# A change to a kernel

A Trainium2 kernel in raw Bass. Each change is traced through the code before it is run; then its result is given, and at the end why.

## The inputs

From the reference program:

~~~python
kernel_name = 'mk_seq_preln_d1_jaxref_r8_d4a0fb'
~~~

The reference program's inputs, by name, type and shape:

~~~text
L0_attn_x: float32 [2, 1024, 128]
L0_attn_Wq: float32 [512, 128]
L0_attn_Wk: float32 [512, 128]
L0_attn_Wv: float32 [1024, 128]
L0_attn_Wg: float32 [1024, 128]
L0_attn_Wo: float32 [128, 1024]
L0_attn_gn_weight: float32 [1024]
L0_attn_gn_bias: float32 [1024]
L0_ffn_centroids: float32 [8, 128]
L0_ffn_ln_g: float32 [8, 128]
L0_ffn_ln_b: float32 [8, 128]
L0_ffn_W1: float32 [8, 128, 512]
L0_ffn_b1: float32 [8, 512]
L0_ffn_W2: float32 [8, 512, 128]
L0_ffn_b2: float32 [8, 128]
~~~

## The kernel

This version passes the check below. Parts that the changes do not touch are left out, as marked.

~~~python
from contextlib import ExitStack
import numpy as np
import concourse.bass as bass
from concourse import mybir
F32 = mybir.dt.float32
F32R = mybir.dt.float32r
I32 = mybir.dt.int32
U32 = mybir.dt.uint32
ALU = mybir.AluOpType
ACT = mybir.ActivationFunctionType
AX = mybir.AxisListType
ds = bass.ds
P = 128
B, T, HID = 2, 1024, 128
H, D, V = 8, 64, 128
NC = T // P
HP = H // 2
E, F = 8, 512
FC = F // P
EPS = 1e-5
NTOK = B * T
NT = NTOK // P
SLOTS = NT + E - 1
SLOTW = 24
QT = NT
RING = 4
LEAD = RING + 1
LAG = LEAD + 1
_at = 0
def _col(n):
    global _at
    _at += n
    return slice(_at - n, _at)
C_ID = _col(P)
C_COS = _col(NC * D)
C_SIN = _col(NC * D)
C_GV = _col(H)
C_EPS = _col(H)
C_GCV = _col(HP * V)
C_MASK = _col(H * P)
C_PART = _col(1)
C_PAD = _col(1)
C_TRI = _col(P)
C_IOTA = _col(P)
C_SLOT = _col(SLOTW)
C_FIRST = _col(E)
C_STEP = _col(NT)
C_TOK = _col(NT)
C_ONES = _col(P)
C_ALL = _at
# ... lines 51 to 79 left out
def preln_retention_moe_kernel(nc, x_in, wqkvg_in, wo_in, gn_in, cen_in, lng_in, lnb_in,
                               w1_in, b1_in, w2_in, b2_in, const_in, out):
    ctx = ExitStack()
    with ctx:
        def sb(name, shape, dt=F32):
            return ctx.enter_context(nc.sbuf_tensor(name, shape, dt))
        def sem(name):
            return ctx.enter_context(nc.semaphore(name))
        payload = nc.dram_tensor("payload", (NTOK, 2 * HID), F32, kind="Internal").ap()
# ... lines 89 to 98 left out
        w1 = sb("w1", [P, E * F])
        w2 = sb("w2", [P, E, FC, HID])
        b2_rep = sb("b2_rep", [P, E * HID])
        b1 = sb("b1", [P, E * FC])
        xn = sb("xn", [P, B, HID])
        xT_hi = sb("xT_hi", [P, B, P], F32R)
# ... lines 105 to 132 left out
        bankA, bankB, bankC, bankD = [ctx.enter_context(nc.psum_tensor(f"bank{c}", [P, 512], F32)) for c in "ABCD"]
        ring = [bankA, bankD, bankB, bankC]
        bankU = [[ctx.enter_context(nc.psum_tensor(f"bankU{b}{par}", [P, 512], F32)) for par in range(2)] for b in range(B)]
        route = sb("route", [P, 128])
        best, first, rank, tile_f, row_f = [route[:, 2 * k:2 * k + 2] for k in range(5)]
        eq, chosen, before, placed = [route[:, 16 + 16 * k:32 + 16 * k].rearrange("p (b e) -> p b e", b=B) for k in range(4)]
# ... lines 139 to 155 left out
        erow = sgf[:, 0:1024].rearrange("p (r n) -> p r n", r=RING)
        eout = sgf[:, 1024:1536].rearrange("p (r n) -> p r n", r=RING)
        resid = sgf[:, 1536:2048].rearrange("p (r n) -> p r n", r=RING)
        exT = sgf[:, 2048:2048 + 2 * P].rearrange("p (a t) -> p a t", a=2)
        hidT = sgf[:, 2560:3584].rearrange("p (a c t) -> p a c t", a=2, c=FC)
        w1_cur = sb("w1_cur", [P, 2, F])
        w2_cur = sb("w2_cur", [P, RING, F])
        b1_cur = sb("b1_cur", [P, RING, FC])
        ident = cst[:, C_ID]
        cos_t = cst[:, C_COS].rearrange("p (n d) -> p n d", d=D)
        sin_t = cst[:, C_SIN].rearrange("p (n d) -> p n d", d=D)
        mask_t = cst[:, C_MASK].rearrange("p (a n) -> p a n", a=2)
        x_in_sem = [sem(f"x_in_sem{i}") for i in range(2)]
        id_in = sem("id_in")
        c_in = [sem(f"c_in{i}") for i in range(2)]
        w_in = [sem(f"w_in{i}") for i in range(3)]
        small_in = sem("small_in")
        wo_in_sem = sem("wo_in_sem")
        w1_in_sem = sem("w1_in_sem")
        w2_in_sem = sem("w2_in_sem")
        b_in = [sem("b1_in_sem"), sem("b2_in_sem")]
        w_hi_done, w_lo_done = sem("w_hi_done"), sem("w_lo_done")
        x_var, x_rstd, x_nb = sem("x_var"), sem("x_rstd"), sem("x_nb")
        xn_done = sem("xn_done")
        xT_mm, xT_hi_done, xT_lo_done = sem("xT_mm"), sem("xT_hi_done"), sem("xT_lo_done")
        g_mm, sg_done = sem("g_mm"), sem("sg_done")
        qk_mm, rot_mul, rot_add = sem("qk_mm"), sem("rot_mul"), sem("rot_add")
        v_mm, v_done = sem("v_mm"), sem("v_done")
        qkT_mm, qkT_done = sem("qkT_mm"), sem("qkT_done")
        sc_mm, sc_done = sem("sc_mm"), sem("sc_done")
        u_mm, u_var, u_rstd, z_done = sem("u_mm"), sem("u_var"), sem("u_rstd"), sem("z_done")
        kg_done, decayed, st_mm, st_done = sem("kg_done"), sem("decayed"), sem("st_mm"), sem("st_done")
        zT_mm, za_done, y_done, y_dve = sem("zT_mm"), sem("za_done"), sem("y_done"), sem("y_dve")
        wo_mm, x2_done = sem("wo_mm"), sem("x2_done")
        z_var, z_rstd, z_nb, z2_done, rn_done, rs_done = (sem(n) for n in ("z_var", "z_rstd", "z_nb", "z2_done", "rn_done", "rs_done"))
        z2T_mm, z2T_done, lg_mm, lg_done = sem("z2T_mm"), sem("z2T_done"), sem("lg_mm"), sem("lg_done")
        pay_out = sem("pay_out")
        dve = sem("dve_chain")
        pool_init, pool_chain = sem("pool_init"), sem("pool_chain")
        chosen_done, rank_mm, rank_read, one_done, ids_mm, ids_add = (
            sem(n) for n in ("chosen_done", "rank_mm", "rank_read", "one_done", "ids_mm", "ids_add"))
        columns_done, plan_done, table_done = sem("columns_done"), sem("plan_done"), sem("table_done")
        row_placed = sem("row_placed")
        e_in = [sem(f"e_in{i}") for i in range(RING)]
        e_out = [sem(f"e_out{i}") for i in range(RING)]
        totals_mm, slots_mm = sem("totals_mm"), sem("slots_mm")
        ezT_mm, exT_done, w1_done, w2_done, h_mm, hid_done = (
            sem(n) for n in ("ezT_mm", "exT_done", "w1_done", "w2_done", "h_mm", "hid_done"))
        y_mm, eo_done, resid_done = (sem(n) for n in ("y_mm", "eo_done", "resid_done"))
        block = ctx.enter_context(nc.Block())
        @block.sync
        def _(sp):
            x_rows = x_in.rearrange("b (n p) d -> p b n d", p=P)
            for b in range(B):
                sp.dma_start(x_all[:, b, 0:2, :], x_rows[:, b, 0:2, :]).then_inc(x_in_sem[0], 16)
            sp.dma_start(cst[:, C_ID], const_in[:, C_ID]).then_inc(id_in, 16)
            for i in range(3):
                sp.dma_start(w_raw[:, 1024 * i:1024 * i + 1024], wqkvg_in[:, 1024 * i:1024 * i + 1024]).then_inc(w_in[i], 16)
            sp.dma_start(cst[:, P:C_GCV.start], const_in[:, P:C_GCV.start]).then_inc(c_in[0], 16)
            for b in range(B):
                sp.dma_start(x_all[:, b, 2:NC, :], x_rows[:, b, 2:NC, :]).then_inc(x_in_sem[1], 16)
            sp.dma_start(cst[:, C_GCV.start:C_ALL], const_in[:, C_GCV.start:C_ALL]).then_inc(c_in[1], 16)
            sp.dma_start(gn[:, :, :], gn_in).then_inc(small_in, 16)
            sp.dma_start(cen[:, :], cen_in).then_inc(small_in, 16)
            sp.dma_start(lng[:, :], lng_in).then_inc(small_in, 16)
            sp.dma_start(lnb[:, :], lnb_in).then_inc(small_in, 16)
            sp.dma_start(wo[:, :, :], wo_in).then_inc(wo_in_sem, 16)
            sp.dma_start(w1[:, :], w1_in).then_inc(w1_in_sem, 16)
            sp.dma_start(w2[:, :, :, :], w2_in).then_inc(w2_in_sem, 16)
            sp.dma_start(b1[:, :], b1_in).then_inc(b_in[0], 16)
            sp.dma_start(b2_rep[:, :], b2_in.partition_broadcast(P)).then_inc(b_in[1], 16)
            def store_rows(n):
                sp.wait_ge(rn_done, n)
                sp.wait_ge(rs_done, n)
                sp.dma_start(payload.rearrange("(b n p) c -> p b n c", b=B, p=P)[:, :, ds(n - 1, 1), :]
                             .rearrange("p b a c -> p b (a c)"), rows[:, :, :]).then_inc(pay_out, 16)
            with sp.Fori(1, NC + 1) as n:
                store_rows(n)
        @block.gpsimd
        def _(pool):
            chain = {"base": 0, "n": 0}
            def link(ins):
                chain["n"] += 1
                ins.then_inc(pool_chain, 1)
                pool.wait_ge(pool_chain, chain["base"] + chain["n"])
            pool.memset(half_row[:, :], -0.5).then_inc(pool_init, 1)
            pool.memset(zero_u[:, :], 0).then_inc(pool_init, 1)
            pool.memset(table[:, :, :], 0).then_inc(pool_init, 1)
            pool.wait_ge(pool_init, 3)
            def rstd(out_ap, in_ap):
                return pool.tensor_tensor(out_ap, in_ap, half_row[:, 0:in_ap.shape[1]], ALU.pow)
            def rstd_heads(n, b):
                pool.wait_ge(u_var, 2 * n + b + 1)
                link(rstd(rs_u[:, b, :], ve_u[:, b, :]))
                pool.tensor_tensor(nb_u[:, b, :], mean_u[:, b, :], rs_u[:, b, :], ALU.mult).then_inc(u_rstd, 1)
            def decay_state(n, b):
                pool.wait_ge(u_mm, 2 * n + b + 1)
                pool.tensor_tensor(state[:, b, :], state[:, b, :], cst[:, C_GCV], ALU.mult).then_inc(decayed, 1)
            def rotate(n, i):
                pool.wait_ge(rot_mul, 4 * n + i + 1)
                pool.tensor_tensor(rot[:, i, :], rot[:, i, :], rot_sin[:, i % 2, :], ALU.add).then_inc(rot_add, 1)
            def gate(n, j):
                pool.wait_ge(za_done, 4 * n + j + 1)
                y = yT[:, 2 * j:2 * j + 2, :].rearrange("p h n -> p (h n)")
                pool.tensor_tensor(y, y, sg[:, ds(n % 2, 1), 2 * j:2 * j + 2, :].rearrange("p a h n -> p (a h n)"),
                                   ALU.mult).then_inc(y_done, 1)
            def weigh_keys(n, b):
                pool.wait_ge(rot_add, 4 * n + 2 * b + 2)
                pool.tensor_tensor(kg[:, b, :].rearrange("p (h d) -> p h d", h=H),
                                   rot[:, 2 * b + 1, :].rearrange("p (h d) -> p h d", h=H),
                                   cst[:, C_GV].unsqueeze(2).broadcast_to([P, H, D]), ALU.mult).then_inc(kg_done, 1)
            def step(n, prev2, prev, cur, next1, next2):
# ... lines 268 to 278 left out
                if cur:
                    rstd_heads(n, 0)
                    if prev and next1:
                        decay_state(n, 0)
                        decay_state(n, 1)
# ... lines 284 to 300 left out
            def rstd_x(i, c):
                pool.wait_ge(x_var, i + 1)
                link(rstd(rs_x[:, c], ve_x[:, c]))
                pool.tensor_tensor(nb_x[:, c], mean_x[:, c], rs_x[:, c], ALU.mult).then_inc(x_nb, 1)
# ... lines 305 to 323 left out
            def place(t, slot):
                pool.tensor_tensor(at[:, slot, :], table[:, ds(t, 1), :].rearrange("p a w -> p (a w)"), zero_u[:, :],
                                   ALU.add).then_inc(row_placed, 1)
            def gather(j, slot):
                pool.indirect_dma_start(out=erow[:, j, :], out_offset=None, in_=payload,
                                        in_offset=bass.IndirectOffsetOnAxis(ap=at[:, slot, 1:2], axis=0),
                                        bounds_check=last_token, oob_is_err=False).then_inc(e_in[j], 16)
            def scatter(j):
                pool.indirect_dma_start(out=out.rearrange("b t d -> (b t) d"), in_=eout[:, j, :], in_offset=None,
                                        out_offset=bass.IndirectOffsetOnAxis(ap=at[:, (j + 1) % RING, 0:1], axis=0),
                                        bounds_check=last_token, oob_is_err=False).then_inc(e_out[j], 16)
            def tile(k, j, turn, has_prev2, has_gather):
                if has_gather:
                    pool.wait_ge(resid_done, k + 1)
                    pool.wait_ge(ezT_mm, k + 2)
                if has_prev2:
                    pool.wait_ge(eo_done, k - 1)
                if not (isinstance(turn, int) and turn == 0):
                    if j > 0:
                        pool.wait_ge(e_out[j - 1], 16 * turn)
                    if j == RING - 1:
                        pool.wait_ge(e_out[j], 16 * turn)
                pool.wait_ge(row_placed, k + LEAD)
                place(k + LEAD, j)
                if has_gather:
                    gather(j, (j - 1) % RING)
                if has_prev2:
                    scatter((j - 2) % RING)
# ... lines 352 to 360 left out
            for j in range(RING):
                tile(j, j, 0, j > 1, True)
            with pool.Fori(1, (SLOTS - 7) // RING) as m:
                for j in range(RING):
                    tile(m * RING + j, j, m, True, True)
            for k in range(SLOTS - 7, SLOTS):
                tile(k, k % RING, k // RING, True, k + 4 < SLOTS)
            pool.wait_ge(eo_done, SLOTS - 1)
            pool.wait_ge(e_out[(SLOTS - 5) % RING], 16 * len(range((SLOTS - 5) % RING, SLOTS - 4, RING)))
            pool.wait_ge(row_placed, SLOTS + LEAD)
            place(SLOTS + LEAD, SLOTS % RING)
            scatter((SLOTS - 2) % RING)
            pool.wait_ge(eo_done, SLOTS)
            pool.wait_ge(row_placed, SLOTS + LEAD + 1)
            scatter((SLOTS - 1) % RING)
            for j in range(RING):
                pool.wait_ge(e_out[j], 16 * len(range(j, SLOTS, RING)))
        @block.scalar
        def _(act):
            def normalise_x(n):
                if isinstance(n, int) and n == 0:
                    act.wait_ge(x_nb, 1)
                else:
                    act.wait_ge(xT_mm, n)
                for b in range(B):
                    a = act.activation(xn[:, b, :], x_all[:, b, ds(n, 1), :].rearrange("p a d -> p (a d)"), ACT.Identity,
                                       scale=rs_x[:, ds(n * B + b, 1)], bias=nb_x[:, ds(n * B + b, 1)])
                a.then_inc(xn_done, 1)
            def x_high(n):
                act.wait_ge(xT_mm, n + 1)
                act.activation(xT_hi[:, :, :].rearrange("p b t -> p (b t)"), bankU[0][1][:, 0:B * P], ACT.Copy).then_inc(xT_hi_done, 1)
            def normalise_heads(n, b):
                act.wait_ge(u_rstd, 2 * n + b + 1)
                for h in range(H):
                    a = act.activation(z[:, b, h * V:(h + 1) * V], bankU[b][h % 2][:, (h // 2) * V:(h // 2 + 1) * V], ACT.Identity,
                                       scale=rs_u[:, b, h:h + 1], bias=nb_u[:, b, h:h + 1])
                a.then_inc(z_done, 1)
            def open_gate(n, prev2):
                for j in range(4):
                    act.wait_ge(g_mm, 4 * n + j + 1)
                    if prev2:
                        act.wait_ge(y_done, 4 * n - 7 + j)
                    act.activation(sg[:, ds(n % 2, 1), 2 * j:2 * j + 2, :].rearrange("p a h n -> p (a h n)"),
                                   ring[j][:, :], ACT.Silu).then_inc(sg_done, 1)
            def weigh_heads(n, j):
                act.wait_ge(zT_mm, 4 * n + 1 + j)
                for h in (2 * j, 2 * j + 1):
                    a = act.activation(yT[:, h, :], bankU[j // 2][j % 2][:, (h % 2) * 256:(h % 2) * 256 + 256], ACT.Identity,
                                       scale=gn[:, 0, h:h + 1], bias=gn[:, 1, h:h + 1])
                a.then_inc(za_done, 1)
            def copy_z2(n, bank):
                act.wait_ge(z2T_mm, n + 1)
                act.activation(z2T[:, :, :].rearrange("p b t -> p (b t)"), bank[:, 0:B * P], ACT.Copy).then_inc(z2T_done, 1)
            def copy_logits(n, bank):
                act.wait_ge(lg_mm, n + 1)
                act.activation(logit[:, :, :].rearrange("p b e -> p (b e)"), bank[:, 256:256 + B * E], ACT.Copy).then_inc(lg_done, 1)
            def copy_v(n):
                for i in range(4):
                    act.wait_ge(v_mm, 4 * n + i + 1)
                    act.activation(v_sb[:, i // 2, 512 * (i % 2):512 * (i % 2) + 512], ring[i][:, :], ACT.Copy).then_inc(v_done, 1)
            def copy_qk(n):
                for i in range(4):
                    act.wait_ge(qkT_mm, 4 * n + i + 1)
                    act.activation(qkT[:, i, :], ring[i][:, :], ACT.Copy).then_inc(qkT_done, 1)
            def step(n, prev2, prev, cur, next1, next2):
                if prev:
                    for j in range(4):
                        weigh_heads(n - 1, j)
                        if j == 1 and not cur:
                            copy_logits(n - 2, bankB)
                if next1:
# ... lines 432 to 436 left out
                if next1:
                    copy_v(n + 1)
                if prev and next1:
                    copy_z2(n - 1, bankU[0][0])
                if next2:
                    x_high(n + 2)
                if next1:
                    copy_qk(n + 1)
                if prev and next1:
                    copy_logits(n - 1, bankU[0][0])
                if cur:
                    normalise_heads(n, 1)
                if not next1:
                    copy_z2(n - 1, bankB)
                if not cur:
                    copy_logits(n - 1, bankB)
            for i in range(3):
                act.wait_ge(w_in[i], 16)
                act.activation(w_hi[:, 1024 * i:1024 * i + 1024], w_raw[:, 1024 * i:1024 * i + 1024], ACT.Copy).then_inc(w_hi_done, 1)
                if i == 0:
                    normalise_x(0)
                elif i == 1:
                    x_high(0)
            normalise_x(1)
            open_gate(0, False)
            copy_v(0)
            x_high(1)
            copy_qk(0)
            act.wait_ge(x_nb, 2)
            act.wait_ge(small_in, 64)
            step(0, False, False, True, True, True)
            step(1, False, True, True, True, True)
            with act.Fori(2, NC - 2) as n:
                step(n, True, True, True, True, True)
            step(NC - 2, True, True, True, True, False)
            step(NC - 1, True, True, True, False, False)
            step(NC, True, True, False, False, False)
            act.wait_ge(plan_done, 1)
            for w in (w1_in_sem, w2_in_sem, b_in[0]):
                act.wait_ge(w, 16)
            def fetch_weights(k, j):
                e = act.value_load(expert_i[0:1, ds(k, 1)], min_val=0, max_val=E - 1)
                act.activation(w1_cur[:, j % 2, :], w1[:, ds(e * F, F)], ACT.Copy)
                act.activation(b1_cur[:, j, :], b1[:, ds(e * FC, FC)], ACT.Copy).then_inc(w1_done, 1)
                act.activation(w2_cur[:, j, :], w2[:, :, :, :].rearrange("p e c d -> p (e c d)")[:, ds(e * F, F)],
                               ACT.Copy).then_inc(w2_done, 1)
            def tile(k, j, has_prev2):
                if has_prev2:
                    act.wait_ge(y_mm, k - 1)
                act.wait_ge(h_mm, k + 1)
                fetch_weights(k + 2, (j + 2) % RING)
            fetch_weights(0, 0)
            fetch_weights(1, 1)
            for j in range(RING):
                tile(j, j, j >= 2)
            with act.Fori(1, (SLOTS - 3) // RING) as m:
                for j in range(RING):
                    tile(m * RING + j, j, True)
            tile(SLOTS - 3, 0, True)
        @block.tensor
        def _(pe):
            def split3(out_ap, l_hi, l_lo, r_hi, r_lo):
                pe.matmul(out_ap, l_hi, r_hi, start=True, stop=False)
                pe.matmul(out_ap, l_hi, r_lo, start=False, stop=False)
                return pe.matmul(out_ap, l_lo, r_hi, start=False, stop=True)
            def x_turn(n):
                pe.wait_ge(xn_done, n + 1)
                for b in range(B):
                    mm = pe.transpose(bankU[0][1][:, b * P:(b + 1) * P], xn[:, b, :], ident)
                mm.then_inc(xT_mm, 1)
            def project_qk(n, free, values):
                pe.wait_ge(xT_lo_done, n + 1)
                for i in range(4):
                    pe.wait_ge(free, values[i])
                    s = slice(1024 + 512 * (i % 2), 1536 + 512 * (i % 2))
                    split3(ring[i][:, :], xT_hi[:, i // 2, :], xT_lo[:, i // 2, :], w_hi[:, s], w_lo[:, s]).then_inc(qk_mm, 1)
            def project_g(n, prev3):
                pe.wait_ge(xT_lo_done, n + 1)
                for j in range(4):
                    if not (isinstance(n, int) and n == 0):
                        pe.wait_ge(rot_mul, 4 * n + j + 1)
                        if j == 0 and prev3:
                            pe.wait_ge(rank_read, n - 2)
                    for c in (2 * j, 2 * j + 1):
                        s = slice(c * P, (c + 1) * P)
                        mm = split3(ring[j][:, (c % 2) * 256:(c % 2) * 256 + 256], w_hi[:, s], w_lo[:, s],
                                    xT_hi[:, :, :].rearrange("p b t -> p (b t)"), xT_lo[:, :, :].rearrange("p b t -> p (b t)"))
                    mm.then_inc(g_mm, 1)
            def project_v(n, prev3, prev2, prev):
                for i in range(4):
                    if not prev:
                        pe.wait_ge(rot_mul, 4 * n + i + 1)
                    elif i == 0:
                        if prev2:
                            pe.wait_ge(x2_done, n - 1)
                        else:
                            pe.wait_ge(sg_done, 4 * n + 1)
                    elif i >= 2:
                        pe.wait_ge(st_done, 2 * n - 3 + i)
                    elif prev3:
                        pe.wait_ge(ids_add, n - 2)
                    else:
                        pe.wait_ge(sg_done, 4 * n + 2)
                    s = slice(2048 + 512 * (i % 2), 2560 + 512 * (i % 2))
                    split3(ring[i][:, :], xT_hi[:, i // 2, :], xT_lo[:, i // 2, :], w_hi[:, s], w_lo[:, s]).then_inc(v_mm, 1)
            def turn_z(n, logits_read, has_x):
                pe.wait_ge(z_done, 2 * n + 2)
                for j in range(4):
                    if j == 0 and logits_read is not None:
                        pe.wait_ge(lg_done, logits_read)
                    if j == 1 and has_x:
                        pe.wait_ge(xT_lo_done, n + 3)
                    for h in (2 * j, 2 * j + 1):
                        for b in range(B):
                            c = (h % 2) * 256 + b * P
                            mm = pe.transpose(bankU[j // 2][j % 2][:, c:c + P], z[:, b, h * V:(h + 1) * V], ident)
                    mm.then_inc(zT_mm, 1)
            def turn_qk(n):
                for i in range(4):
                    pe.wait_ge(rot_add, 4 * n + i + 1)
                    pe.wait_ge(v_done, 4 * n + i + 1)
                    for p in range(HP):
                        mm = pe.transpose(ring[i][:, p * P:(p + 1) * P], rot[:, i, p * P:(p + 1) * P], ident)
                    mm.then_inc(qkT_mm, 1)
            def rank_tokens(n, bank):
                pe.wait_ge(chosen_done, n + 1)
                o = bank[:, 0:B * E]
                pe.matmul(o, cst[:, C_TRI], chosen.rearrange("p b e -> p (b e)"), start=True, stop=False)
                pe.matmul(o, cst[:, C_ONES], before.rearrange("p b e -> p (b e)"), start=False, stop=True).then_inc(rank_mm, 1)
            def spread_tokens(n):
                pe.wait_ge(one_done, n + 1)
                for b in range(B):
                    mm = pe.matmul(bankD[:, 0:P], one_tile[:, b, :, :].rearrange("p e q -> p (e q)"), one_row[:, b, :],
                                   start=(b == 0), stop=(b == B - 1))
                mm.then_inc(ids_mm, 1)
            def scores(n, b):
                pe.wait_ge(qkT_done, 4 * n + 2 * b + 2)
                for h in range(H):
                    par, p = h % 2, h // 2
                    q = qkT[par * D:(par + 1) * D, 2 * b, p * P:(p + 1) * P]
                    k = qkT[par * D:(par + 1) * D, 2 * b + 1, p * P:(p + 1) * P]
                    mm = pe.matmul(ring[2 * b + par][:, p * P:(p + 1) * P], k, q, start=True, stop=True)
                    if h >= H - 2:
                        mm.then_inc(sc_mm, 1)
            def project_out_pair(n, j):
                if j % 2 == 0:
                    pe.wait_ge(y_done, 4 * n + j // 2 + 1)
                else:
                    pe.wait_ge(y_dve, j // 2 + 1)
                for h in (2 * j, 2 * j + 1):
                    for b in range(B):
                        mm = pe.matmul([bankC, bankU[0][0]][b][:, 0:HID], yT[:, h, b * P:(b + 1) * P], wo[:, h, :],
                                       start=(h == 0), stop=(h == H - 1))
                return mm
            def project_out(n):
                pe.wait_ge(y_done, 4 * n + 4)
                for b in range(B):
                    for h in range(H):
                        mm = pe.matmul(bankA[:, b * HID:(b + 1) * HID], yT[:, h, b * P:(b + 1) * P], wo[:, h, :],
                                       start=(h == 0), stop=(h == H - 1))
                mm.then_inc(wo_mm, 1)
            def retain(n, b, prev):
# ... lines 599 to 602 left out
                for p in range(HP):
                    if prev:
                        for par in range(2):
                            hs = slice(par * D, (par + 1) * D)
                            pe.matmul(bankU[b][par][:, p * V:(p + 1) * V], qkT[hs, 2 * b, p * P:(p + 1) * P],
                                      state[hs, b, p * V:(p + 1) * V], start=True, stop=False)
                    for par in range(2):
                        h = 2 * p + par
                        mm = pe.matmul(bankU[b][par][:, p * V:(p + 1) * V], prob[:, b, par, p * P:(p + 1) * P],
                                       v_sb[:, b, h * V:(h + 1) * V], start=not prev, stop=True)
                mm.then_inc(u_mm, 1)
            def update_state(n, b):
                pe.wait_ge(kg_done, 2 * n + b + 1)
                pe.wait_ge(sg_done, 4 * n + 7 + b)
                for h in range(H):
                    par, p = h % 2, h // 2
                    mm = pe.matmul([bankB, bankC][b][par * D:(par + 1) * D, p * V:(p + 1) * V],
                                   kg[:, b, h * D:(h + 1) * D], v_sb[:, b, h * V:(h + 1) * V], start=True, stop=True)
                mm.then_inc(st_mm, 1)
            def turn_z2(n, bank):
                pe.wait_ge(z2_done, n + 1)
                for b in range(B):
                    mm = pe.transpose(bank[:, b * P:(b + 1) * P], z2[:, b, :], ident)
                mm.then_inc(z2T_mm, 1)
            def logits(n, bank):
                pe.wait_ge(z2T_done, n + 1)
                for b in range(B):
                    mm = pe.matmul(bank[:, 256 + b * E:256 + (b + 1) * E], z2T[:, b, :], cen[:, :], start=True, stop=True)
                mm.then_inc(lg_mm, 1)
            def step(n, prev2, prev, cur, next1, next2):
# ... lines 633 to 635 left out
                if prev:
                    turn_z(n - 1, (n - 1 if cur else n - 2) if prev2 else None, next1)
                if next1:
                    project_qk(n + 1, sc_done, [4 * n + i + 1 for i in range(4)])
                if not cur:
                    logits(n - 2, bankB)
                    pe.wait_ge(rank_read, n - 2)
                    project_out_pair(n - 1, 0)
                    project_out_pair(n - 1, 1)
                if cur and not next1:
                    retain(n, 0, prev)
                if prev2:
# ... lines 648 to 650 left out
                    elif cur:
                        pe.wait_ge(sc_done, 4 * n + 4)
                        rank_tokens(n - 2, bankC)
                    else:
                        pe.wait_ge(x2_done, n - 1)
                        rank_tokens(n - 2, bankA)
# ... lines 657 to 660 left out
                if cur:
                    retain(n, 1, prev)
                    if prev2 and next1:
                        pe.wait_ge(sg_done, 4 * n + 6)
                        spread_tokens(n - 2)
                if prev and cur:
                    if next1:
                        pe.wait_ge(sg_done, 4 * n + 5)
                    else:
                        pe.wait_ge(sc_done, 4 * n + 1)
                    project_out(n - 1)
                    if not next1:
                        pe.wait_ge(sc_done, 4 * n + 2)
                        spread_tokens(n - 2)
                if not cur:
                    project_out_pair(n - 1, 2)
                    project_out_pair(n - 1, 3).then_inc(wo_mm, 1)
                if next1:
# ... lines 679 to 681 left out
                    if prev:
                        pe.wait_ge(z_done, 2 * n + 1)
                        turn_z2(n - 1, bankU[0][0])
                elif cur:
                    pe.wait_ge(sc_done, 4 * n + 3)
                    turn_z2(n - 1, bankB)
                else:
                    pe.wait_ge(lg_done, n - 1)
                    turn_z2(n - 1, bankB)
# ... lines 691 to 696 left out
                if next1:
                    turn_qk(n + 1)
                if next1 and prev:
                    logits(n - 1, bankU[0][0])
            pe.wait_ge(id_in, 16)
            x_turn(0)
            pe.wait_ge(w_lo_done, 1)
            project_g(0, False)
            pe.wait_ge(w_lo_done, 2)
            project_qk(0, sg_done, [1, 2, 3, 4])
            pe.wait_ge(w_lo_done, 3)
            project_v(0, False, False, False)
            x_turn(1)
            turn_qk(0)
            step(0, False, False, True, True, True)
            pe.wait_ge(c_in[1], 16)
            pe.wait_ge(small_in, 64)
            pe.wait_ge(wo_in_sem, 16)
            step(1, False, True, True, True, True)
            with pe.Fori(2, NC - 2) as n:
                step(n, True, True, True, True, True)
            step(NC - 2, True, True, True, True, False)
            step(NC - 1, True, True, True, False, False)
            step(NC, True, True, False, False, False)
            pe.wait_ge(chosen_done, NC)
            for i, a in enumerate((before, chosen)):
                mm = pe.matmul(bankC[:, 0:E], cst[:, C_ONES], a[:, B - 1, :], start=(i == 0), stop=(i == 1))
            mm.then_inc(totals_mm, 1)
            pe.wait_ge(x2_done, NC)
            rank_tokens(NC - 1, bankA)
            pe.wait_ge(ids_add, NC - 1)
            spread_tokens(NC - 1)
            pe.wait_ge(columns_done, 1)
            pe.wait_ge(ids_add, NC)
            pe.matmul(bankC[:, 0:SLOTW], ids[:, :], slot_col[:, :], start=True, stop=True).then_inc(slots_mm, 1)
            def turn_rows(k, j, turn):
                pe.wait_ge(e_in[j], 16 * (turn + 1))
                if not (isinstance(k, int) and k < 2):
                    pe.wait_ge(exT_done, k - 1)
                pe.transpose([bankA, bankB][j % 2][:, 0:P], erow[:, j, HID:2 * HID], ident).then_inc(ezT_mm, 1)
            def first_layer(k, j):
                pe.wait_ge(w1_done, k + 1)
                pe.wait_ge(exT_done, k + 1)
                if not (isinstance(k, int) and k < 2):
                    pe.wait_ge(hid_done, k - 1)
                for c in range(FC):
                    mm = pe.matmul(bankU[0][j % 2][:, c * P:(c + 1) * P], w1_cur[:, j % 2, c * P:(c + 1) * P], exT[:, j % 2, :],
                                   start=True, stop=True)
                mm.then_inc(h_mm, 1)
            def second_layer(k, j):
                pe.wait_ge(w2_done, k + 1)
                pe.wait_ge(hid_done, k + 1)
                if not (isinstance(k, int) and k < 2):
                    pe.wait_ge(eo_done, k - 1)
                for c in range(FC):
                    mm = pe.matmul(bankU[1][j % 2][:, 0:HID], hidT[:, j % 2, c, :], w2_cur[:, j, c * HID:(c + 1) * HID],
                                   start=(c == 0), stop=(c == FC - 1))
                mm.then_inc(y_mm, 1)
            def tile(k, j, turn, has_prev, has_next2):
                first_layer(k, j)
                if has_next2:
                    turn_rows(k + 2, (j + 2) % RING, turn + (j + 2) // RING)
                if has_prev:
                    second_layer(k - 1, (j - 1) % RING)
            turn_rows(0, 0, 0)
            first_layer(0, 0)
            turn_rows(1, 1, 0)
            turn_rows(2, 2, 0)
            for j in range(1, RING):
                tile(j, j, 0, j > 0, True)
            with pe.Fori(1, (SLOTS - 3) // RING) as m:
                for j in range(RING):
                    tile(m * RING + j, j, m, True, True)
            for j in range(3):
                tile(SLOTS - 3 + j, j, SLOTS // RING, True, j < 1)
            second_layer(SLOTS - 1, (SLOTS - 1) % RING)
        @block.vector
        def _(eng):
            chain = {"base": 0, "n": 0}
            def link(ins):
                chain["n"] += 1
                ins.then_inc(dve, 1)
                eng.wait_ge(dve, chain["base"] + chain["n"])
            def merge_stats(st, mean, tmp):
                eng.tensor_tensor(tmp[0], st[:, :, 1], st[:, :, 4], ALU.subtract)
                eng.tensor_tensor(tmp[1], st[:, :, 2], st[:, :, 5], ALU.add)
                link(eng.tensor_tensor(tmp[2], st[:, :, 1], st[:, :, 4], ALU.add))
                eng.tensor_scalar(mean, tmp[2], -0.5, None, ALU.mult)
                link(eng.tensor_tensor(tmp[0], tmp[0], tmp[0], ALU.mult))
                link(eng.scalar_tensor_tensor(out=tmp[1], in0=tmp[0], scalar=P / 4.0, in1=tmp[1], op0=ALU.mult, op1=ALU.add))
            def x_low(n):
                eng.wait_ge(xT_hi_done, n + 1)
                eng.tensor_tensor(xT_lo[:, :, :].rearrange("p b t -> p (b t)"), bankU[0][1][:, 0:B * P],
                                  xT_hi[:, :, :].rearrange("p b t -> p (b t)").bitcast(F32), ALU.subtract).then_inc(xT_lo_done, 1)
            def rotate(n, i, prev):
                eng.wait_ge(qk_mm, 4 * n + i + 1)
                src = ring[i][:, :].rearrange("p (h d) -> p h d", h=H)
                cos = cos_t[:, ds(n, 1), :].broadcast_to([P, H, D])
                if i % 2 and prev:
                    eng.wait_ge(kg_done, 2 * n - 1 + i // 2)
                eng.tensor_tensor(rot[:, i, :].rearrange("p (h d) -> p h d", h=H), src, cos, ALU.mult)
                if i >= 2:
                    eng.wait_ge(rot_add, 4 * n + i - 1)
                swapped = ring[i][:, :].rearrange("p (h s d) -> p h s d", h=H, s=2)[:, :, ::-1, :]
                sin = sin_t[:, ds(n, 1), :].rearrange("p a (s d) -> p a s d", s=2).broadcast_to([P, H, 2, D // 2])
                eng.tensor_tensor(rot_sin[:, i % 2, :].rearrange("p (h s d) -> p h s d", h=H, s=2), swapped, sin,
                                  ALU.mult).then_inc(rot_mul, 1)
            def head_stats(n, b):
                eng.wait_ge(u_mm, 2 * n + b + 1)
                for h in range(H):
                    ins = eng.bn_stats(st_u[:, b, h, :], bankU[b][h % 2][:, (h // 2) * V:(h // 2 + 1) * V])
                link(ins)
                merge_stats(st_u[:, b, :, :], mean_u[:, b, :], tmp_u)
                eng.scalar_tensor_tensor(out=ve_u[:, b, :], in0=tmp_u[1], scalar=1.0 / V, in1=cst[:, C_EPS],
                                         op0=ALU.mult, op1=ALU.add).then_inc(u_var, 1)
            def gate(n, j):
                eng.wait_ge(za_done, 4 * n + j + 1)
                y = yT[:, 2 * j:2 * j + 2, :].rearrange("p h n -> p (h n)")
                eng.tensor_tensor(y, y, sg[:, n % 2, 2 * j:2 * j + 2, :].rearrange("p h n -> p (h n)"), ALU.mult).then_inc(y_dve, 1)
            def state_add(n, b, has_prev):
                eng.wait_ge(st_mm, 2 * n + b + 1)
                bank = [bankB, bankC][b]
                if has_prev:
                    eng.wait_ge(decayed, 2 * n - 2 + b + 1)
                    ins = eng.tensor_tensor(state[:, b, :], bank[:, :], state[:, b, :], ALU.add)
                else:
                    ins = eng.tensor_copy(state[:, b, :], bank[:, :])
                ins.then_inc(st_done, 1)
            def per_token(ap, n):
                return ap.unsqueeze(2).broadcast_to([P, B, n])
# ... lines 827 to 842 left out
            def add_tokens(n):
                eng.wait_ge(ids_mm, n + 1)
                eng.tensor_tensor(ids[:, :], ids[:, :], bankD[:, 0:P], ALU.add).then_inc(ids_add, 1)
            def choose(n):
                eng.wait_ge(lg_done, n + 1)
                link(eng.tensor_tensor(before[:, 0, :], before[:, 1, :], chosen[:, 1, :], ALU.add))
                link(eng.tensor_reduce(best, logit[:, :, :], AX.X, ALU.max))
                link(eng.tensor_tensor(eq, logit[:, :, :], per_token(best, E), ALU.is_ge))
                link(eng.tensor_tensor(eq, eq, cst[:, C_FIRST].unsqueeze(1).broadcast_to([P, B, E]), ALU.mult))
                link(eng.tensor_reduce(first, eq, AX.X, ALU.max))
                link(eng.tensor_tensor(chosen, eq, per_token(first, E), ALU.is_equal))
                eng.tensor_tensor(before[:, 1, :], before[:, 0, :], chosen[:, 0, :], ALU.add).then_inc(chosen_done, 1)
                eng.wait_ge(chosen_done, n + 1)
            def step(n, prev2, prev, cur, next1, next2):
                if cur:
                    for i in range(4):
                        eng.wait_ge(sc_mm, 4 * n + i + 1)
                        eng.tensor_tensor(prob[:, i // 2, i % 2, :], ring[i][:, :], mask_t[:, i % 2, :], ALU.mult).then_inc(sc_done, 1)
                if not cur:
                    gate(n - 1, 1)
                if prev2:
                    choose(n - 2)
                if not cur:
                    gate(n - 1, 3)
                if next1:
                    for i in range(4):
                        rotate(n + 1, i, True)
                if prev2 and (next1 or not cur):
                    place_tokens(n - 2, bankA)
                if cur:
                    head_stats(n, 0)
                    head_stats(n, 1)
                if prev2 and next1:
                    add_tokens(n - 2)
                if cur and not next1:
                    place_tokens(n - 2, bankC)
                if prev:
                    eng.wait_ge(wo_mm, n)
                    if cur:
                        eng.tensor_tensor(x2[:, :, :], x_all[:, :, ds(n - 1, 1), :].rearrange("p b a d -> p b (a d)"),
                                          bankA[:, 0:B * HID].rearrange("p (b d) -> p b d", b=B), ALU.add).then_inc(x2_done, 1)
                    else:
                        for b in range(B):
                            ins = eng.tensor_tensor(x2[:, b, :], x_all[:, b, n - 1, :], [bankC, bankU[0][0]][b][:, 0:HID], ALU.add)
                        ins.then_inc(x2_done, 1)
                    eng.wait_ge(x2_done, n)
                    for b in range(B):
                        ins = eng.bn_stats(st_z[:, b, :], x2[:, b, :])
                    link(ins)
                    merge_stats(st_z, mean_z, tmp_z)
                    eng.tensor_scalar(var_z, tmp_z[1], 1.0 / P, None, ALU.mult)
# ... lines 894 to 897 left out
                if prev:
                    eng.wait_ge(z_rstd, 2 * n - 1)
                    for b in range(B):
                        ins = eng.tensor_scalar(z2[:, b, :], x2[:, b, :], mean_z[:, b:b + 1], rs_z[:, b:b + 1], ALU.add, ALU.mult)
                    ins.then_inc(z2_done, 1)
                    eng.wait_ge(z2_done, n)
                    if prev2:
                        eng.wait_ge(pay_out, 16 * n - 16)
                    eng.wait_ge(z_rstd, 2 * n)
                    for b in range(B):
                        ins = eng.tensor_scalar(rows[:, b, HID:2 * HID], z2[:, b, :], rs2_z[:, b:b + 1], None, ALU.mult)
                    ins.then_inc(rn_done, 1)
                if cur and not next1:
                    add_tokens(n - 2)
                if next2:
                    x_low(n + 2)
            def x_stats(i, n0, n1):
                eng.wait_ge(x_in_sem[i], 16 * B)
                for n in range(n0, n1):
                    for b in range(B):
                        ins = eng.bn_stats(st_x[:, n * B + b, :], x_all[:, b, n, :])
                link(ins)
                c = slice(n0 * B, n1 * B)
                merge_stats(st_x[:, c, :], mean_x[:, c], [t[:, c] for t in tmp_x])
                eng.tensor_scalar(ve_x[:, c], tmp_x[1][:, c], 1.0 / P, EPS, ALU.mult, ALU.add).then_inc(x_var, 1)
# ... lines 923 to 937 left out
            x_low(1)
            step(0, False, False, True, True, True)
            step(1, False, True, True, True, True)
            links = 5 + 4 + 2 * 4 + 6
            base = chain["n"]
            with eng.Fori(2, NC - 2) as n:
                chain.update(base=(n - 2) * links + base, n=0)
                step(n, True, True, True, True, True)
                assert chain["n"] == links, chain["n"]
            chain.update(base=(NC - 4) * links + base, n=0)
            step(NC - 2, True, True, True, True, False)
            step(NC - 1, True, True, True, False, False)
            step(NC, True, True, False, False, False)
            choose(NC - 1)
            add_tokens(NC - 2)
            eng.wait_ge(totals_mm, 1)
            link(eng.tensor_tensor(over, bankC[:, 0:E].unsqueeze(2).broadcast_to([P, E, QT]),
                                   cst[:, C_STEP].unsqueeze(1).broadcast_to([P, E, QT]), ALU.is_gt))
            link(eng.tensor_reduce(ntile, over, AX.X, ALU.add))
            eng.tensor_scalar(spare, ntile, -1.0, float(QT), ALU.mult, ALU.add)
            link(eng.tensor_tensor_scan(tile_end, ntile, zero8, 0.0, ALU.add, ALU.add))
            place_tokens(NC - 1, bankA)
            link(eng.tensor_tensor(below, tile_end.unsqueeze(1).broadcast_to([P, SLOTW, E]),
                                   cst[:, C_SLOT].unsqueeze(2).broadcast_to([P, SLOTW, E]), ALU.is_le))
            link(eng.tensor_tensor(below2, below, spare.unsqueeze(1).broadcast_to([P, SLOTW, E]), ALU.mult))
            link(eng.tensor_reduce(col, below2, AX.X, ALU.add))
            link(eng.tensor_tensor(col, col, cst[:, C_SLOT], ALU.add))
            eng.tensor_scalar(slot_col[:, :], col, cst[:, C_PART], None, ALU.is_equal).then_inc(columns_done, 1)
            add_tokens(NC - 1)
            link(eng.tensor_reduce(passed, below, AX.X, ALU.add))
            eng.tensor_scalar(expert_i[:, :], passed[0:1, :], float(E - 1), None, ALU.min).then_inc(plan_done, 1)
            eng.wait_ge(slots_mm, 1)
            link(eng.tensor_scalar(empty, bankC[:, 0:SLOTW], 0.0, cst[:, C_PAD], ALU.is_equal, ALU.mult))
            eng.tensor_scalar(table[:, 0:SLOTW, 1], bankC[:, 0:SLOTW], -1.0, 0.0, ALU.add, ALU.max)
            eng.scalar_tensor_tensor(out=table[:, LAG:LAG + SLOTW, 0], in0=bankC[:, 0:SLOTW], scalar=-1.0, in1=empty, op0=ALU.add,
                                     op1=ALU.add).then_inc(table_done, 1)
            eng.wait_ge(b_in[1], 16)
            def take_rows(k, j, turn, e):
                eng.wait_ge(ezT_mm, k + 1)
                eng.tensor_scalar(exT[:, j % 2, :], [bankA, bankB][j % 2][:, 0:P], lng[:, ds(e, 1)], lnb[:, ds(e, 1)],
                                  ALU.mult, ALU.add).then_inc(exT_done, 1)
                if not (isinstance(k, int) and k < RING):
                    eng.wait_ge(eo_done, k - 3)
                eng.wait_ge(e_in[j], 16 * (turn + 1))
                eng.tensor_tensor(resid[:, j, :], erow[:, j, 0:HID], b2_rep[:, ds(e * HID, HID)], ALU.add).then_inc(resid_done, 1)
            def hidden(k, j, has_prev2):
                eng.wait_ge(w1_done, k + 1)
                if has_prev2:
                    eng.wait_ge(y_mm, k - 1)
                eng.wait_ge(h_mm, k + 1)
                for c in range(FC):
                    ins = eng.tensor_scalar(hidT[:, j % 2, c, :], bankU[0][j % 2][:, c * P:(c + 1) * P], b1_cur[:, j, c:c + 1], 0.0,
                                            ALU.add, ALU.max)
                ins.then_inc(hid_done, 1)
            def finish(k, j):
                eng.wait_ge(y_mm, k + 1)
                eng.wait_ge(resid_done, k + 1)
                eng.tensor_tensor(eout[:, j, :], bankU[1][j % 2][:, 0:HID], resid[:, j, :], ALU.add).then_inc(eo_done, 1)
            def expert(k):
                return eng.value_load(expert_i[0:1, ds(k, 1)], min_val=0, max_val=E - 1)
            def tile(k, j, turn, has_prev, has_next2, stored=None):
                e = expert(k + 2) if has_next2 else None
                hidden(k, j, stored is not None or j >= 2)
                if has_next2:
                    take_rows(k + 2, (j + 2) % RING, turn + (j + 2) // RING, e)
                if stored is not None and j > 0:
                    eng.wait_ge(e_out[j - 1], stored)
                if stored is not None and j == RING - 1:
                    eng.wait_ge(e_out[j], stored)
                if has_prev:
                    finish(k - 1, (j - 1) % RING)
            eng.wait_ge(plan_done, 1)
            for j in range(2):
                take_rows(j, j, 0, expert(j))
            for j in range(RING):
                tile(j, j, 0, j > 0, True)
            with eng.Fori(1, (SLOTS - 3) // RING) as m:
                for j in range(RING):
                    tile(m * RING + j, j, m, True, True, 16 * m)
            for j in range(3):
                tile(SLOTS - 3 + j, j, SLOTS // RING, True, j < 1, 16 * (SLOTS // RING))
            eng.wait_ge(e_out[2], 16 * (SLOTS // RING))
            finish(SLOTS - 1, (SLOTS - 1) % RING)
def kernel(L0_attn_x, L0_attn_Wq, L0_attn_Wk, L0_attn_Wv, L0_attn_Wg, L0_attn_Wo, L0_attn_gn_weight, L0_attn_gn_bias,
           L0_ffn_centroids, L0_ffn_ln_g, L0_ffn_ln_b, L0_ffn_W1, L0_ffn_b1, L0_ffn_W2, L0_ffn_b2):
    import concourse.bacc as bacc
    from concourse.bass_utils import run_bass_kernel_spmd
    def a(v):
        return np.asarray(v)
    c = np.ascontiguousarray
    ins = {
        "x": c(a(L0_attn_x)),
        "wqkvg": c(np.concatenate([a(w) for w in (L0_attn_Wg, L0_attn_Wq, L0_attn_Wk, L0_attn_Wv)], 0).T),
        "wo": c(a(L0_attn_Wo).reshape(HID, H, V).transpose(2, 1, 0)),
        "gn": c(np.stack([a(L0_attn_gn_weight), a(L0_attn_gn_bias)]).reshape(2, H, V).transpose(2, 0, 1)),
        "cen": c(a(L0_ffn_centroids).T),
        "lng": c(a(L0_ffn_ln_g).T),
        "lnb": c(a(L0_ffn_ln_b).T),
        "w1": c(a(L0_ffn_W1).transpose(1, 0, 2).reshape(HID, E * F)),
        "b1": c(a(L0_ffn_b1).reshape(E, FC, P).transpose(2, 0, 1).reshape(P, E * FC)),
        "w2": c(a(L0_ffn_W2).reshape(E, FC, P, HID).transpose(2, 0, 1, 3)),
        "b2": c(a(L0_ffn_b2).reshape(-1)),
        "constants": constants(),
    }
    nc = bacc.Bacc("TRN2", target_bir_lowering=False, num_devices=1)
    args = [nc.dram_tensor(f"in_{n}", v.shape, mybir.dt.from_np(v.dtype), kind="ExternalInput").ap() for n, v in ins.items()]
    out = nc.dram_tensor("out", (B, T, HID), F32, kind="ExternalOutput").ap()
    preln_retention_moe_kernel(nc, *args, out)
    r = run_bass_kernel_spmd(nc, [{f"in_{n}": v for n, v in ins.items()}], core_ids=[0])
    return r.results[0]["out"]
~~~

## The check

Each version is built for the chip and then run in the instruction-level simulator with its race detector on. The run must end, and the outputs must be finite and agree with the reference within bounds. A version can fail by a data race, a semaphore race, a deadlock, NaN or inf, wrong values, a read of memory that it has not written, or a refusal by the build. The simulator fills memory that was never written with NaN and refuses most reads of bytes that still belong to an earlier tile.

## Change 1, to the kernel above

~~~diff
--- before.py
+++ after.py
@@ -199,8 +199,8 @@
         e_in = [sem(f"e_in{i}") for i in range(RING)]
         e_out = [sem(f"e_out{i}") for i in range(RING)]
         totals_mm, slots_mm = sem("totals_mm"), sem("slots_mm")
-        ezT_mm, exT_done, w1_done, w2_done, h_mm, hid_done = (
-            sem(n) for n in ("ezT_mm", "exT_done", "w1_done", "w2_done", "h_mm", "hid_done"))
+        ezT_mm, exT_done, w1_done, w2_done, h_mm, hid_done, last_half_done = (
+            sem(n) for n in ("ezT_mm", "exT_done", "w1_done", "w2_done", "h_mm", "hid_done", "last_half_done"))
         y_mm, eo_done, resid_done = (sem(n) for n in ("y_mm", "eo_done", "resid_done"))
         block = ctx.enter_context(nc.Block())
         @block.sync
@@ -493,6 +493,13 @@
                 for j in range(RING):
                     tile(m * RING + j, j, True)
             tile(SLOTS - 3, 0, True)
+            k, j = SLOTS - 1, (SLOTS - 1) % RING
+            act.wait_ge(y_mm, k - 1)
+            act.wait_ge(h_mm, k + 1)
+            for c in range(FC // 2, FC):
+                a = act.activation(hidT[:, j % 2, c, :], bankU[0][j % 2][:, c * P:(c + 1) * P], ACT.Relu,
+                                   bias=b1_cur[:, j, c:c + 1])
+            a.then_inc(last_half_done, 1)
         @block.tensor
         def _(pe):
             def split3(out_ap, l_hi, l_lo, r_hi, r_lo):
@@ -759,16 +766,15 @@
                 if has_prev:
                     second_layer(k - 1, (j - 1) % RING)
             turn_rows(0, 0, 0)
-            first_layer(0, 0)
             turn_rows(1, 1, 0)
-            turn_rows(2, 2, 0)
-            for j in range(1, RING):
+            for j in range(RING):
                 tile(j, j, 0, j > 0, True)
             with pe.Fori(1, (SLOTS - 3) // RING) as m:
                 for j in range(RING):
                     tile(m * RING + j, j, m, True, True)
             for j in range(3):
                 tile(SLOTS - 3 + j, j, SLOTS // RING, True, j < 1)
+            pe.wait_ge(last_half_done, 1)
             second_layer(SLOTS - 1, (SLOTS - 1) % RING)
         @block.vector
         def _(eng):
@@ -981,11 +987,12 @@
                 eng.wait_ge(e_in[j], 16 * (turn + 1))
                 eng.tensor_tensor(resid[:, j, :], erow[:, j, 0:HID], b2_rep[:, ds(e * HID, HID)], ALU.add).then_inc(resid_done, 1)
             def hidden(k, j, has_prev2):
+                last = isinstance(k, int) and k == SLOTS - 1
                 eng.wait_ge(w1_done, k + 1)
                 if has_prev2:
                     eng.wait_ge(y_mm, k - 1)
                 eng.wait_ge(h_mm, k + 1)
-                for c in range(FC):
+                for c in range(FC // 2 if last else FC):
                     ins = eng.tensor_scalar(hidT[:, j % 2, c, :], bankU[0][j % 2][:, c * P:(c + 1) * P], b1_cur[:, j, c:c + 1], 0.0,
                                             ALU.add, ALU.max)
                 ins.then_inc(hid_done, 1)
~~~

### Trace

1. The hunks, in order.
   - Semaphore list: a seventh name, `last_half_done`, is added.
   - ScalarE tail: after `tile(SLOTS - 3, 0, True)`, two waits and two Relu activations are added. They read `bankU[0][j % 2]` and `b1_cur`, write `hidT` chunks 2 and 3, and increment `last_half_done`.
   - TensorE opening: explicit `first_layer(0, 0)` and `turn_rows(2, 2, 0)` go, and the tile loop starts at 0.
   - TensorE tail: `pe.wait_ge(last_half_done, 1)` before the final `second_layer`.
   - VectorE `hidden`: when k is the Python integer `SLOTS - 1`, only `FC // 2` chunks are computed.

2. Constants. NTOK = 2048, NT = 16, SLOTS = 16 + 8 - 1 = 23, FC = 4, RING = 4. The last tile is k = 22, j = 22 % 4 = 2, so `j % 2` = 0. The bank in question is `bankU[0][0]` and the hidden half is `hidT[:, 0]`.

3. The new semaphore. Seven targets unpack seven names. It has one increment, by the second activation, and one waiter at value 1. No loop repeats either, so no other increment can satisfy the wait.

4. Opening order on TensorE. Before: turn 0, first 0, turn 1, turn 2, then tiles 1 to 3. After: turn 0, turn 1, then tile 0, which is `first_layer(0, 0)`, `turn_rows(2, 2, 0 + 2 // 4 = 0)`, and no second layer because `j > 0` is false. Only turn 1 and first 0 swap.
   - Could turn 1 block first 0 for ever? It waits on `e_in[1]` at 16 only; k = 1 skips the `exT_done` wait. The printed pool `tile(0)` gathers into ring entry 0 and first waits `ezT_mm` at 2, so that gather is for a later row. The gathers that start the ring lie in the omitted lines, but the old order also needed `e_in[1]` before tile 1, and nothing printed makes that gather depend on `h_mm` of tile 0.
   - VectorE runs `take_rows(0)` and `take_rows(1)` before `hidden(0)`. Take 1 needs `ezT_mm` at 2, which now arrives earlier. First 0 needs `exT_done` at 1, which take 0 supplies after turn 0. No cycle appears.
   - Bank B is written by turn 1. Its earlier reader is `copy_logits(NC - 1, bankB)`; `choose(NC - 1)` waits for that copy before the table from which the gathers are placed. Turn 2 rewrites bank A after `exT_done` reaches 1, still stated in `turn_rows`.

5. Tile numbers after the prologue. The loop runs m = 1 to 4, k = 4 to 19. The tail is k = 20, 21, 22 with Python integers. Does `last` fire in the loop? There k is a register expression, so `isinstance(k, int)` is false; in the tail it is true only at 22. The VectorE tile 22 thus writes chunks 0 and 1 and increments `hid_done` to 23.

6. Does ScalarE have valid operands? `tile(20, 0, True)` ends with `fetch_weights(22, 2)`, which writes `b1_cur[:, 2, :]`. The new code reads that as a bias on the same engine. Program order alone is not completion, but `h_mm` at 23 needs `first_layer(22)`, which waits `w1_done` at 23, and that increment is attached to the `b1_cur` copy. The read is ordered through TensorE. A `[P, 1]` bias, PSUM input and SBUF output are ordinary for an activation; relu(x + b) equals the add-then-max it replaces.

7. Is overwriting `hidT[:, 0, 2:4]` safe? Its previous reader is `second_layer(20)`, whose completion makes `y_mm` 21. The new wait is `k - 1` = 21. That closes the reuse. The final `second_layer(22)` waits `hid_done` at 23 and `last_half_done` at 1, so all four chunks are present before it reads. ScalarE and VectorE write disjoint columns of `hidT`.

8. Does the tail deadlock? TensorE order: first 20, turn 22, second 19; first 21, second 20 (`y_mm` 21); first 22 (`h_mm` 23); second 21; wait; second 22. ScalarE needs only `y_mm` 21 and `h_mm` 23, both issued before the new wait. It finishes.

9. Who reads `bankU[0][0]` at tile 22? VectorE: `eng.wait_ge(h_mm, k + 1)`, then `bankU[0][j % 2][:, c * P:(c + 1) * P]` for c = 0, 1, columns 0 to 255. ScalarE: `act.wait_ge(h_mm, k + 1)`, then the same bank for c = 2, 3, columns 256 to 511. The tensor is [P, 512] F32, 2048 bytes per partition, which is exactly one bank; both cover all 128 partitions, so all four quadrants.
   - Does anything order the two? ScalarE waits on `y_mm` and `h_mm`; VectorE on `w1_done`, `y_mm` and `h_mm`. Neither waits for `hid_done` or `last_half_done` of the other before reading. Those two meet only at TensorE, after both reads.
   - Are disjoint columns, and reads on both sides, enough? The Trainium skill, on PSUM bank collisions, says that two engines on one bank and quadrant collide, ScalarE read against VectorE read included, with disjoint columns no help, and that the reader must be guarded by a semaphore.
   - Could timing keep them apart? VectorE leaves `finish(20)` once `y_mm` is 21, before first 22 ends, barring a late earlier wait. ScalarE has only the fetch for 22 behind it, whose `w1_cur` weights first 22 needed. Both then wake on the same `h_mm` value, and each has two instructions of 128 columns.

10. Does the old code ever leave two such readers unordered? The printed pairs are chained: `x_low` waits `xT_hi_done` after the ScalarE read, and `normalise_heads` waits `u_rstd`, which follows the VectorE statistics. The expert phase gave each bank one reader. The new pair is of a new kind.

11. Weighing. Arithmetic, semaphore counts, reuse of `hidT`, bias ordering and the opening swap all close. The unordered ScalarE and VectorE accesses to `bankU[0][0]` at k = 22 stay open, with both engines released by the same increment. The forecast is a PSUM bank conflict, reported as a data race; the remaining doubt is whether the detector counts two reads.

Verdict before the run: it fails with a data race (chance of passing: 22 in 100).

### Result

The version failed with a data race.

~~~text
PsumBankConflict: PSUM bank conflict (core 0): Activation READ(bankU00) and the earlier DVE READ(bankU00) both use PSUM bank 4, partitions 0-31, and nothing orders them: the earlier instruction is DVE instruction #832 and engine Activation is only synchronized with DVE instructions through #823.
Prior Instruction I-4005 : DVE TensorScalarPtr out=[dt.float32@sg_set+2688:[[4096, 128], [1, 128]]] in=[dt.float32@bankU00_set+128:[[512, 128], [1, 128]], dt.float32@b1_cur_set+9:[[16, 128], [1, 1]], 0] op0=AluOpType.add reverse0=False op1=AluOpType.max reverse1=False apply_transpose=False is_tensor_scalar_addr=False is_scalar_tensor_tensor=False is_tensor_tensor_scan=False negate_second_output=False  update:S[hid_done]++1
Current Instruction I-1375 : ACT Activation wait:S[h_mm]>=23 out=[dt.float32@sg_set+2816:[[4096, 128], [1, 128]]] in=[dt.float32@bankU00_set+256:[[512, 128], [1, 128]], dt.float32@b1_cur_set+10:[[16, 128], [1, 1]], 1, 0] func=ActivationFunctionType.Relu 
~~~

## Trying a fix

Step 9 found it: DVE's chunk 1 (`bankU00_set+128`, #832) and Activation's chunk 2 (`+256`, `h_mm>=23`) share PSUM bank 4. A semaphore would serialise the halves; putting Activation's chunks in `bankD`, already released through `ids_add`, keeps them independent.

~~~diff
--- before.py
+++ after.py
@@ -498,5 +498,5 @@
             act.wait_ge(h_mm, k + 1)
             for c in range(FC // 2, FC):
-                a = act.activation(hidT[:, j % 2, c, :], bankU[0][j % 2][:, c * P:(c + 1) * P], ACT.Relu,
+                a = act.activation(hidT[:, j % 2, c, :], bankD[:, c * P:(c + 1) * P], ACT.Relu,
                                    bias=b1_cur[:, j, c:c + 1])
             a.then_inc(last_half_done, 1)
@@ -748,5 +748,6 @@
                     pe.wait_ge(hid_done, k - 1)
                 for c in range(FC):
-                    mm = pe.matmul(bankU[0][j % 2][:, c * P:(c + 1) * P], w1_cur[:, j % 2, c * P:(c + 1) * P], exT[:, j % 2, :],
+                    bank = bankD if isinstance(k, int) and k == SLOTS - 1 and c >= FC // 2 else bankU[0][j % 2]
+                    mm = pe.matmul(bank[:, c * P:(c + 1) * P], w1_cur[:, j % 2, c * P:(c + 1) * P], exT[:, j % 2, :],
                                    start=True, stop=True)
                 mm.then_inc(h_mm, 1)
~~~

Each reader at k = 22 now has its own bank. TensorE waited for `ids_add` at NC before the expert phase, whose printed code does not use `bankD`, so its old data is free. The last matmul still raises `h_mm` to 23, after all four chunks. No count or allocation changes. The remaining risk is a second fault behind the first, in the `hidT` ordering or the swapped opening; both appear closed. Chance of passing: 91 in 100.

The patched version passed the check.

The run confirms that the check finds no unordered pair once ScalarE's chunks 2 and 3 are in `bankD`; the patched version was not run on a chip. The patch cures the fault: no wait is added, and the two halves stay independent. It gives up no part of the change; it only takes a bank that the printed expert phase leaves idle. The opening swap passed with it, but no run tested that hunk alone.

## Why change 1 failed

The rule that decides the case is in the Trainium skill's PSUM page: accesses by two engines to one bank and quadrant must be kept apart, two reads and disjoint columns included. Before the change VectorE alone read this bank in the expert phase, so nothing had to order a second reader. A chip would be harmed as well when the reads overlap: the page measured the collision error, with colliding readers mostly getting wrong data.

The trace in hindsight. Step 9 decided it, and its numbers hold against the code and the printed instructions.

The doubt left in step 11, whether the detector counts two reads, is settled: it does. Step 4 rested partly on left-out lines, the gathers that start the ring. The run of the patched version ended, so the new opening order does not deadlock in the simulator. The trace named no second fault, and the patched version showed none.

To carry over. When a change lets two different engines access one PSUM bank in the same quadrant, reads included, look for a chain of waits that orders the two accesses, or place them in different banks or different quadrants; disjoint columns and a shared producer semaphore do not provide an order.
